# A change to a kernel

A Trainium2 kernel in raw Bass. Each change is traced through the code before it is run; then its result is given, and at the end why.

## The inputs

The reference program's inputs, by name, type and shape:

~~~text
x: float32 [625, 512]
src: int32 [10000]
dst: int32 [10000]
edge_attr_64: float32 [10000, 64]
edge_weight: float32 [10000]
node_vec1: float32 [625, 1]
L0_gnn_W_e: float32 [8, 512, 64]
L0_gnn_W_r: float32 [8, 512, 64]
L0_gnn_a: float32 [8, 320]
L0_ffn_w_gate: float32 [1408, 512]
L0_ffn_w_up: float32 [1408, 512]
L0_ffn_w_down: float32 [512, 1408]
L1_gnn_Wm: float32 [512, 256]
L1_gnn_bm: float32 [256]
L1_gnn_W1: float32 [512, 128]
L1_gnn_b1: float32 [128]
L1_gnn_gamma: float32 [128]
L1_gnn_beta: float32 [128]
L1_gnn_W2: float32 [128, 512]
L1_gnn_b2: float32 [512]
L1_ffn_gate_w: float32 [512, 8]
L1_ffn_W1: float32 [8, 512, 64]
L1_ffn_W2: float32 [8, 64, 512]
L1_ffn_W3: float32 [8, 512, 64]
L2_gnn_Ws: float32 [3, 576, 512]
L2_gnn_bs: float32 [3, 512]
L2_gnn_gammas: float32 [3, 512]
L2_gnn_betas: float32 [3, 512]
L2_ffn_Wg: float32 [512, 8]
L2_ffn_W1: float32 [8, 512, 64]
L2_ffn_b1: float32 [8, 64]
L2_ffn_W2: float32 [8, 64, 512]
L2_ffn_b2: float32 [8, 512]
L3_gnn_f_w1: float32 [64, 16]
L3_gnn_f_b1: float32 [16]
L3_gnn_f_w2: float32 [16, 16]
L3_gnn_f_b2: float32 [16]
L3_gnn_s1_w: float32 [4, 16, 512]
L3_gnn_s1_b: float32 [4, 512]
L3_gnn_b1_w: float32 [4, 16, 512]
L3_gnn_b1_b: float32 [4, 512]
L3_gnn_wq: float32 [4, 512, 512]
L3_gnn_bq: float32 [4, 512]
L3_gnn_wk: float32 [4, 512, 512]
L3_gnn_bk: float32 [4, 512]
L3_gnn_wv: float32 [4, 512, 512]
L3_gnn_bv: float32 [4, 512]
L3_gnn_wo: float32 [4, 512, 512]
L3_gnn_bo: float32 [4, 512]
L3_gnn_s2_w: float32 [4, 16, 512]
L3_gnn_s2_b: float32 [4, 512]
L3_gnn_b2_w: float32 [4, 16, 512]
L3_gnn_b2_b: float32 [4, 512]
L3_gnn_m_w1: float32 [4, 512, 512]
L3_gnn_m_b1: float32 [4, 512]
L3_gnn_m_w2: float32 [4, 512, 512]
L3_gnn_m_b2: float32 [4, 512]
L3_ffn_gate_w: float32 [8, 512]
L3_ffn_biases: float32 [8]
L3_ffn_w1: float32 [8, 512, 1024]
L3_ffn_w3: float32 [8, 512, 1024]
L3_ffn_w2: float32 [8, 1024, 512]
L3_ffn_sw1: float32 [512, 1024]
L3_ffn_sw3: float32 [512, 1024]
L3_ffn_sw2: float32 [1024, 512]
~~~

## The kernel

This version passes the check below. Parts that the changes do not touch are left out, as marked.

~~~python
from contextlib import ExitStack, contextmanager
import numpy as np
import concourse.bass as bass
from concourse import mybir
F32, F32R, BF16, I16, I32, U32 = (mybir.dt.float32, mybir.dt.float32r, mybir.dt.bfloat16,
                                  mybir.dt.int16, mybir.dt.int32, mybir.dt.uint32)
ALU, ACT, AX = mybir.AluOpType, mybir.ActivationFunctionType, mybir.AxisListType
N, E, D = 625, 10000, 512
P, NT = 125, 5
ET = E // P
GROUPS = ET // 4
CHUNKS = GROUPS // 2
PAIR_ROWS = 128 * 3053
K4 = D // 128
HEADS0, DH0 = 8, 64
HEADS3 = 4
BLOCKS = 4
# ... lines 18 to 22 left out
STEPS = 10
MARKS = ET // STEPS
# ... lines 25 to 32 left out
SHARED_1 = NT + 2 * SLOTS_X
LAST_UNIT = SHARED_1 + NT
# ... lines 35 to 40 stand in the diff
R_END = 4736
class Tally:
    def __init__(self, engine):
        self.engine, self.count, self.turn, self.per, self.base = engine, {}, None, {}, {}
    def add(self, sem, n=1):
        self.count[sem.name] = self.count.get(sem.name, 0) + n
        return self.now(sem)
    def now(self, sem):
        c = self.count.get(sem.name, 0)
        if self.turn is None:
            return c
        return self.turn * self.per.get(sem.name, 0) + c
# ... lines 53 to 55 left out
        self.turn, self.per, before = turn, per, dict(self.count)
# ... lines 57 to 115 left out
def bcast(row, at, n, parts):
    return row[bass.ds(at, n)].partition_broadcast(parts)
class Slot:
    def __init__(self, ap, filled, taken):
        self.ap, self.filled, self.taken = ap, filled, taken
class Slots:
    def __init__(self, slots, tally):
        self.slots, self.tally, self.turn = slots, tally, {"T": 0, "W": 0, "N": 0}
# ... lines 124 to 127 left out
        before = None if first else self.tally.now(s.filled)
        return s, self.tally.add(s.filled), before
    def skip(self, **kinds):
        for kind, n in kinds.items():
            for _ in range(n):
                self.next(kind)
    def align(self):
        self.turn = {"T": 0, "W": 0, "N": 0}
def program(nc, a, out, loops):
    ctx = ExitStack()
    def sb(name, shape, dt=F32):
        return ctx.enter_context(nc.sbuf_tensor(name, shape, dt))
# ... lines 140 to 142 left out
    def sem(name):
        return ctx.enter_context(nc.semaphore(name))
# ... lines 145 to 149 left out
    with ctx:
        X = sb("X", [128, NT, D])
        Y = sb("Y", [128, NT, D])
        HRT_LOW = passing("HRT_LOW", [128, 4, N + 1], F32R)
        XT = sb("XT", [128, K4 * N + 4])[:, 0:K4 * N].rearrange("p (c n) -> p c n", c=K4)
        with nc.sbuf_tensor("WR_left", [128, 2 * K4 * D], F32):
            LEFT = passing("LEFT", [128, 2, 2, 4, P], F32R)
        WR = sb("WR", [128, 2, 3, K4 * D])
# ... lines 158 to 170 left out
        MODW = sb("MODW", [128, 4, D])
        BR = sb("BR", [128, 3, D])
        CS = sb("CS", [128, C_END])
        PC = sb("PC", [128, 3 * K4 * BLOCKS])
        FW = sb("FW", [64, 16 + 128 + 1])
        FB2 = sb("FB2", [128, 1])
# ... lines 177 to 191 left out
        IDST_ROWS = sb("IDST", [128, ET], U32)
        IDST = IDST_ROWS[0:P, :]
        SIDX = sb("SIDX", [128, ET], U32)
        FS_ROWS = sb("FS", [128, 9 * ET])
        FS = FS_ROWS[0:P, :].rearrange("p (r e) -> p r e", r=9)
# ... lines 197 to 199 left out
        U = sb("U", [P, NT, HEADS0])
        UP = sb("UP", [P, NT, HEADS0, 2])
        SH = sb("SH", [P, 2, HEADS0, 2])
        SLOPES = sb("SLOPES", [P, 2])
# ... lines 204 to 212 stand in the diff
        UVT = sb("UVT", [128, 3, 4 * HEADS0])
        HT_, XL_, PT_, KT_, V_, PR_ = 0, 2500, 5060, 8185, 10745, 13305
# ... lines 215 to 217 left out
        with nc.sbuf_tensor("AR_parts", [128, HR_], F32):
            HR = passing("HR", [128, NT, HEADS0, 2, DH0], F32R)
# ... lines 220 to 224 left out
        def view(at, parts, *shape, dt=F32):
            n = 1
            for s in shape:
                n *= s
            words = n if dt in (F32, I32, U32) else (n + 1) // 2
            v = AR[0:parts, at:at + words]
            if dt != F32:
                v = v.bitcast(dt)[:, 0:n]
            if len(shape) == 1:
                return v
            names = "abc"[:len(shape)]
            return v.rearrange(f"p ({' '.join(names)}) -> p {' '.join(names)}",
                               **{k: s for k, s in zip(names[1:], shape[1:])})
# ... lines 238 to 242 left out
        V = view(V_, P, NT, D)
        PRB = view(PR_, P, NT, N)
        ROWS = view(PR_, P, R_END)
        HOT = [HOT0, HOT1]
        IDB = [view(12696 + 2000 * b, 128, 2, 1000, dt=I32) for b in range(2)]
        APART = [view(16696 + 250 * b, P, 4 * P, dt=BF16) for b in range(4)]
        SAME = [view(500 * b, P, MARKS, P, dt=BF16) for b in range(2)]
        THIRD = WR[:, 0, 2, :]
        SRC_ROWS, DST_ROWS = (THIRD[0:ET, P * i:P * (i + 1)].bitcast(I32) for i in range(2))
        WEIGHT_ROWS, KEYT, EXP_ROWS = (THIRD[0:ET, P * i:P * (i + 1)] for i in range(2, 5))
        V3 = THIRD[:, 640:1024].rearrange("p (c n) -> p c n", c=K4)
# ... lines 254 to 259 stand in the diff
              for b in range(4)]
        ZB = YF[0:P, 2276:2532].bitcast(BF16)
        FIRST = WR[:, 0, 0, :]
# ... lines 263 to 268 left out
        SUMS_IN = [MODW[0:P, 1:4, :].rearrange("p a b -> p (a b)")[:, 0:2 * N].rearrange(
            "p (q c) -> p q c", c=2), BR[0:P, :, :].rearrange("p a b -> p (a b)")[:, 0:2 * N].rearrange(
            "p (q c) -> p q c", c=2)]
        TWICE = BR[0:1, 1:3, :].rearrange("p a b -> p (a b)")
# ... lines 273 to 295 left out
        SP0 = [view(HT_ + 625 * b, P, N) for b in range(4)]
        PTS = [view(HR_ + 2 * NT * D + 5000 + 625 * b, P, NT, P) for b in range(2)]
        SG = [view(PT_ + 625 * b, 128, N) for b in range(2)]
        ROW = [view(PT_ + 1250 + 512 * b, P, D) for b in range(2)]
        MF = view(KT_, P, NT, 256)
        HB = view(V_, P, NT, 128)
        HBT = view(V_ + 640, 128, N)
        GE = [[view(PT_ + 1250 + 512 * (2 * b + i), P, D) for i in range(2)] for b in range(2)]
        EMB = view(PT_, 64, N)
        EMN = view(PT_ + 625, 64, N)
        EMR = view(PT_ + 1250, 64, N)
# ... lines 307 to 313 stand in the diff
        SCL = [[WR[:, 0, 1, 1024 + D * b:1024 + D * (b + 1)] for b in range(2)]] + 2 * [
            [BR[:, 1 + b, :] for b in range(2)]]
        ID = CS[:, C_ID:C_ID + 128]
        SEL = CS[0:8, C_SEL:C_SEL + D]
        def wm(s, j, n=D):
            return WR[:, s, j, :].rearrange("p (c n) -> p c n", c=K4)[:, :, 0:n]
        PS = ctx.enter_context(nc.psum_tensor("PS", [128, 8 * BANK], F32))
        slots = {}
        for kind, at, size in (("T", 0, BANK), ("W", 2 * BANK, 2 * BANK), ("N", 6 * BANK, BANK)):
            slots[kind] = [Slot(PS[:, at + k * size:at + (k + 1) * size], sem(f"filled_{kind}{k}"),
# ... lines 324 to 327 left out
        x_in, consts_in, index_in, arow_in, small_in = map(sem, (
            "x_in", "consts_in", "index_in", "arow_in", "small_in"))
        loaded = [sem("weights_in_0"), sem("weights_in_1")]
# ... lines 331 to 333 left out
        vector_step = sem("vector_step")
        start_done = sem("pool_constants")
# ... lines 336 to 341 stand in the diff
        weighed_ready = sem("weighed_ready")
        scattered = sem("scores_scattered")
        sums_scattered = [sem(f"sums_scattered_{b}") for b in range(2)]
        clear_row_ready, sums_cleared = sem("clear_row_ready"), sem("sums_cleared")
        scores_cleared = sem("scores_cleared")
        keys_ready, totals_ready = sem("keys_ready"), sem("totals_ready")
# ... lines 348 to 391 left out
        def loads(sp):
            n = Tally("sp")
            sp.dma_start(CS[:, :], a["consts"]).then_inc(consts_in, 16)
            for lo, hi in zip(WIDE_ROWS, WIDE_ROWS[1:]):
                sp.dma_start(X[lo:hi, :, :], a["x"].rearrange("(t p) d -> p t d", p=P)[lo:hi])\
                  .then_inc(x_in, 16)
            batch = [0]
            def load(mats):
# ... lines 400 to 403 left out
                for dst, src in mats:
                    sp.dma_start(dst, src).then_inc(loaded[k % 2], 16)
                    landed[k % 2] += 16
            def mat(s, j, name, at=None):
# ... lines 408 to 413 stand in the diff
                    sp.dma_start(IDB[j % 2][:, r, :], bcast(ids, 1000 * j, 1000, 128))\
                      .then_inc(ids_in[j % 2], 16)
# ... lines 416 to 420 left out
            for b in range(2):
                sp.dma_start(pair_sums[b].rearrange("(p q) c -> p (q c)", p=128)
                             .rearrange("p (a q) -> p a q", a=2),
                             FLAT[1].unsqueeze(1).broadcast_to([128, 2, 3053])).then_inc(sums_cleared, 16)
            edge_ids(0)
            edge_ids(1)
# ... lines 427 to 432 stand in the diff
            for g in range(4):
                edge_rows(g)
# ... lines 435 to 468 left out
            sp.dma_start(ROWS, bcast(a["rows"], 0, R_END, P)).then_inc(rows_in, 16)
# ... lines 470 to 482 left out
            def mlp_rows(i):
# ... lines 484 to 486 left out
                sp.dma_start(BR[0:P, 2, :], bcast(a["brow"], i * 3 * D + 2 * D, D, P)).then_inc(br2_in, 16)
            sp.dma_start(EMN, bcast(a["noise"], 0, N, 64)).then_inc(noise_in, 16)
            sp.wait_ge(mod_split, 1)
            for q in range(4):
                sp.dma_start(x_slots[512 * q:512 * (q + 1), :].rearrange("(p s) d -> p s d", p=128),
                             MODW[:, :, :]).then_inc(slots_zeroed, 16)
            sp.dma_start(x_slots[2048:2048 + 128, :], MODW[:, 0, :]).then_inc(slots_zeroed, 16)
            sp.wait_ge(slots_zeroed, 16 * 5)
            k0 = batch[0]
            with sp.Fori(0, BLOCKS) as i:
# ... lines 497 to 499 left out
                for j in range(3):
                    sp.dma_start(WR[:, 1, j, :], a["qkv"][bass.ds(i * 3 + j, 1)].rearrange(
                        "a p n -> (a p) n")).then_inc(loaded[1], 16)
# ... lines 503 to 505 left out
                for j in range(3):
                    sp.dma_start(WR[:, 0, j, :], a["omm"][bass.ds(i * 3 + j, 1)].rearrange(
                        "a p n -> (a p) n")).then_inc(loaded[0], 16)
# ... lines 509 to 549 left out
        def _(sp):
            loads(sp)
            for t in range(NT):
                sp.wait_ge(out_ready, t + 1)
                sp.dma_start(out[P * t:P * (t + 1), :], X[0:P, t, :]).then_inc(out_done, 16)
            sp.wait_ge(out_done, 16 * NT)
        @block.tensor
        def _(pe):
            n = Tally("pe")
            psum = Slots(slots, n)
            mm = nc.tensor.matmul
            def fill(kind):
                s, _, before = psum.next(kind)
                if before is not None:
                    pe.wait_ge(s.taken, before)
                return s
            def weights(s, mats):
                pe.wait_ge(loaded[s], n.add(loaded[s], 16 * mats))
            def weights_done():
                pe.drain().then_inc(weights_used, 1)
            def wide(s, parts, terms, lhs, rhs):
                for c0, c1 in ((0, MAIN), (MAIN, N)):
                    for k in range(terms):
                        last = mm(s.ap[0:parts, c0:c1], lhs(k), rhs(k)[:, c0:c1],
                                  start=(k == 0), stop=(k == terms - 1))
                last.then_inc(s.filled, 1)
# ... lines 576 to 579 left out
            def tile(t):
                return slice(P * t, P * (t + 1))
# ... lines 582 to 591 left out
            def transpose_y():
                turn_y(y_ready)
            def all_taken(kinds):
                for kind in kinds:
                    for s in slots[kind]:
                        pe.wait_ge(s.taken, n.now(s.filled))
# ... lines 598 to 609 left out
            def project_narrow(w, t, cols=D, extra=()):
                s = fill("N")
                narrow(s, cols, list(extra) + [(XT[:, k, tile(t)], w[:, k, 0:cols]) for k in range(K4)])
            pe.wait_ge(consts_in, 16)
            pe.wait_ge(start_done, 9)
            s = fill("N")
            pe.wait_ge(layer_ready, n.add(layer_ready))
            nc.tensor.transpose(s.ap[0:1, 0:ET], SM[0:ET, 0:1], ID[0:ET, 0:ET]).then_inc(s.filled, 1)
            s = fill("N")
            pe.wait_ge(layer_ready, n.add(layer_ready))
            mm(s.ap[0:ET, 0:1], ONES[0:1, 0:ET], SM[0:1, 1:2], start=True, stop=True).then_inc(s.filled, 1)
# ... lines 621 to 638 stand in the diff
                s = fill("W")
                for keys, taken in marked:
                    pe.wait_ge(keys.taken, taken)
                for k in range(MARKS):
                    last = mm(s.ap[0:P, 4 * k:4 * k + 4], SAME[i % 2][:, k, :], CWP[:, MARKS * i + k, :],
                              start=True, stop=True)
                last.then_inc(s.filled, 1)
            for i in range(STEPS):
                marked = [keys_of_tiles(2 * i), keys_of_tiles(2 * i + 1)]
                if i:
                    totals(i - 1, before)
                before = marked
# ... lines 651 to 670 stand in the diff
            def zero(banks):
                for at, size in banks:
                    mm(PS[0:128, at:at + size], ZB[:, 0:128], ZB[:, 0:size], start=True,
                       stop=False, skip_group_check=True)
            def close(banks):
                for at, size in banks:
                    last = mm(PS[0:128, at:at + size], ZB[:, 0:128], ZB[:, 0:size], start=False,
# ... lines 678 to 721 left out
            def quantized(u):
                for k, (j, c, width) in enumerate(groups_of(u)):
                    g = fill("T")
                    pe.wait_ge(absw_ready, n.add(absw_ready))
                    mm(g.ap[:, 0:width], ONES[:, :], AW[u][k % 2][:, 0:width], start=True, stop=True)\
                        .then_inc(g.filled, 1)
                    yield
            left_at = []
            def left(u):
                if u == 0:
                    pe.wait_ge(uv_ready, 3)
                if u >= 2 * NT:
                    return
                t, q = divmod(u, 2)
                s = fill("T")
                for h in range(4):
                    last = mm(s.ap[:, P * h:P * (h + 1)], SPREAD[:, 4 * q + h, :],
                              HRT[4 * q + h][:, tile(t)].bitcast(F32), start=True, stop=True)
                last.then_inc(s.filled, 1)
                left_at.append((s, n.now(s.filled)))
            def raw(k):
                u, h = divmod(k, 4)
# ... lines 744 to 851 left out
            for t in range(NT):
                s = fill("T")
                pe.wait_ge(layer_ready, n.add(layer_ready))
                nc.tensor.transpose(s.ap[:, 0:P], HB[:, t, :], ID[0:P, 0:P]).then_inc(s.filled, 1)
# ... lines 856 to 861 left out
            pe.wait_ge(small_in, 16 * SMALLS)
# ... lines 863 to 902 left out
            pe.wait_ge(s.taken, n.now(s.filled))
# ... lines 904 to 1012 left out
            def down(k):
# ... lines 1014 to 1016 left out
                n, rows = sum_of(k), rows_of(k)
# ... lines 1018 to 1066 left out
        def _(act):
            n = Tally("act")
            psum = Slots(slots, n)
            fn = nc.scalar.activation
            def take(kind):
                s, k, _ = psum.next(kind)
                act.wait_ge(s.filled, k)
                return s
            def tile(t):
                return slice(P * t, P * (t + 1))
# ... lines 1077 to 1098 stand in the diff
                    fn(XT[:, :, tile(t)], s.ap[:, 0:4 * P].rearrange("p (c n) -> p c n", c=K4), ACT.Copy)\
                        .then_inc(s.taken, 1)
# ... lines 1101 to 1107 left out
            for t in range(NT):
                s = take("N")
                fn(HR[0:P, t, :, 0, :], s.ap[0:P, :].rearrange("p (h d) -> p h d", d=DH0), ACT.Copy)
                fn(Y[0:P, t, :], s.ap[0:P, :], ACT.Copy).then_inc(s.taken, 1)
# ... lines 1112 to 1123 stand in the diff
                    act.wait_ge(ids_in[g // 2 % 2], 32 * (g // 4 + 1))
                if q >= 4:
# ... lines 1126 to 1141 left out
            act.wait_ge(weights_used, 1)
            apart(0)
# ... lines 1144 to 1149 stand in the diff
                        apart(q + 1)
                    from_hot(q)
                    if k == 0:
# ... lines 1153 to 1155 left out
                        fn(S1[g % PARTS][:, :, 0:64], ER[g % 4], ACT.Copy).then_inc(high_ready, 1)
                    if k == 2:
                        act.wait_ge(edge_read, g + 1)
                        fn(S1[g % PARTS][:, :, 64:128], ERR[b], ACT.Copy).then_inc(middle_ready, 1)
                    if k == 4:
                        act.wait_ge(last_ready, g + 1)
                        fn(S2[g % PARTS][:, :, 0:64], ERR[b], ACT.Copy).then_inc(low_ready, 1)
# ... lines 1163 to 1177 left out
            fn(EA2[0:65, :], PS[0:65, 4 * BANK:4 * BANK + N], ACT.Copy).then_inc(graph_taken, 1)
            done = [0]
            def quantized(u, late=False):
# ... lines 1181 to 1188 left out
                act.wait_ge(loaded[(u + 1) % 2], n.now(loaded[(u + 1) % 2]) + 48)
# ... lines 1190 to 1215 left out
            def bent(k):
# ... lines 1217 to 1220 left out
                fn(BENT[k % 4], SP0[k % 4], ACT.Relu, bias=U[:, t, h:h + 1]).then_inc(bent_ready, 1)
# ... lines 1222 to 1227 left out
            def turned_head(k):
                act.wait_ge(heads_turned, k + 1)
                fn(PTS[k % 2], TURNED[:, :, 0:P], ACT.Copy).then_inc(heads_taken, 1)
            HEADS_ALL = NT * HEADS0
            left(0)
            left(1)
            for k in range(4):
                bent(k)
                if k:
                    exp_scores(k - 1)
            act.wait_ge(uv_ready, 3)
            ahead = quantized(0, late=True)
            turned_head(0)
            for k in range(HEADS_ALL):
                if k + 3 < HEADS_ALL:
                    exp_scores(k + 3)
# ... lines 1244 to 1254 left out
            for s in slots["N"]:
                act.wait_ge(s.filled, n.now(s.filled))
            psum.align()
            def ffn_unit(chunks=K4, scaled=False, between=lambda: None):
# ... lines 1259 to 1267 left out
                if scaled:
                    for t in range(NT):
                        s = take("T")
                        fn(CT8[:, tile(t)], s.ap[0:8, 0:P], ACT.Copy).then_inc(s.taken, 1)
# ... lines 1272 to 1285 left out
            for f in range(4):
                s = take("W")
                fn(HT[:, f, :], s.ap[:, 0:N], ACT.Copy).then_inc(s.taken, 1)
            psum.skip(N=NT)
            for t in range(NT):
                s = take("T")
                fn(HBT[:, tile(t)], s.ap[:, 0:P], ACT.Copy).then_inc(s.taken, 1)
# ... lines 1293 to 1302 left out
            for l in range(3):
                for f in range(K4):
                    s = take("W")
                    fn(HT[:, f, :], s.ap[:, 0:N], ACT.Copy).then_inc(s.taken, 1)
# ... lines 1307 to 1326 left out
            act.wait_ge(small_in, 16 * SMALLS)
            fn(ZC, s.ap[0:16, 0:N], ACT.Silu, bias=FW[0:16, 144:145]).then_inc(s.taken, 1)
            s = take("W")
            act.wait_ge(emb_ready, 2)
            fn(COND4[:, :], s.ap[:, 0:N], ACT.Identity, bias=FB2[:, 0:1]).then_inc(s.taken, 1)
            act.wait_ge(s.taken, n.now(s.filled))
            fn(CONDR[:, :], COND4[:, :], ACT.Copy).then_inc(cond_rounded, 1)
            psum.align()
            def round_weights(j, rows_in_):
                act.wait_ge(rows_in_, n.add(rows_in_, 64))
                fn(MODR[:, :, :], MODW[:, j:j + 2, :], ACT.Copy).then_inc(mod_rounded, 1)
            with act.Fori(0, BLOCKS) as i, n.loop(i, BLOCKS, loops, "block"):
# ... lines 1339 to 1342 left out
                for h in range(HEADS3):
                    psum.skip(W=1)
                    s = take("W")
                    fn(KT[:, h, :], s.ap[:, 0:N], ACT.Identity,
                       bias=PC[:, bass.ds(i * 12 + 4 + h, 1)]).then_inc(s.taken, 1)
# ... lines 1348 to 1356 left out
                for h in range(HEADS3):
# ... lines 1358 to 1371 left out
                    fn(XT[:, h, :], s.ap[:, 0:N], ACT.Copy).then_inc(s.taken, 1)
                psum.skip(N=NT, W=NT)
                transpose_y()
                for m in range(K4):
                    s = take("W")
                    fn(HT[:, m, :], s.ap[:, 0:N], ACT.Relu,
                       bias=PC[:, bass.ds(i * 12 + 8 + m, 1)]).then_inc(s.taken, 1)
# ... lines 1379 to 1386 left out
            def turned_copy(n, dst, rows):
                act.wait_ge(turned, n + 1)
                fn(dst[:, :, 0:rows], bank(n % 2, 128, K4 * rows).rearrange("p (c n) -> p c n", c=K4),
                   ACT.Copy).then_inc(turned_taken, 1)
# ... lines 1391 to 1394 left out
            for k in range(LAST_UNIT + 1):
# ... lines 1396 to 1409 left out
                if k and not is_shared(k - 1) and (k - 1 - ROUTED_0) % 2 == 1:
# ... lines 1411 to 1414 left out
                    fn(YO[s % 2], bank(6 + sum_of(k - 1) % 2, ROWS_A_SLOT), ACT.Copy).then_inc(sum_copied, 1)
        @block.gpsimd
        def _(pool):
# ... lines 1418 to 1430 left out
            def inverse_roots(tiles=range(NT)):
                for t in tiles:
                    pool.wait_ge(var_ready, n.add(var_ready))
# ... lines 1434 to 1439 stand in the diff
                if m % MARKS == 0:
                    pool.wait_ge(totals_ready, m // MARKS + 1)
# ... lines 1442 to 1454 left out
                    in_=TS[:, m % SCORES_AHEAD, :], in_offset=None).then_inc(scattered, 16)
# ... lines 1456 to 1461 stand in the diff
                for k, (j, c, width) in enumerate(groups_of(u)):
                    w = wm((u + 1) % 2, j)[:, c, 0:width]
# ... lines 1464 to 1547 left out
        def _(dve):
# ... lines 1549 to 1551 left out
            def take(kind):
                s, k, _ = psum.next(kind)
                dve.wait_ge(s.filled, k)
                return s
            def step(ins):
                ins.then_inc(vector_step, 1)
                dve.wait_ge(vector_step, n.add(vector_step))
# ... lines 1559 to 1564 left out
            def tile(t):
                return slice(P * t, P * (t + 1))
            def stats(t, src):
                step(v.bn_stats(ST[:, t, :], src))
                carry()
                step(v.bn_aggr(MV[:, t, :], ST[:, t, :]))
                v.tensor_scalar(VE[:, t:t + 1], MV[:, t, 1:2], 1e-5, None, ALU.add).then_inc(var_ready, 1)
# ... lines 1572 to 1574 left out
            def norm_y(t):
                norm(t, Y[0:P, t, :], X[0:P, t, :]).then_inc(y_ready, 1)
                n.add(y_ready)
            def followed(first, second):
                for t in range(NT + 1):
                    if t < NT:
                        first(t)
                    if t:
                        second(t - 1)
            def add_to_stream(t, s, scalar=None, dst=X):
# ... lines 1585 to 1590 left out
                dve.wait_ge(s.taken, n.now(s.filled))
            v.memset(FLAT[1], 0.0).then_inc(clear_row_ready, 1)
            v.memset(FLAT[0], NEG).then_inc(clear_row_ready, 1)
# ... lines 1594 to 1621 stand in the diff
            dve.wait_ge(s.taken, n.now(s.filled))
            step(v.tensor_copy(CWP[:, :, 1], FS[:, 0, :]))
            step(v.tensor_tensor(FS[:, 5, :], FS[:, 0, :], CWP[:, :, 1], ALU.subtract))
# ... lines 1625 to 1633 stand in the diff
                    for k in range(4):
                        m = 4 * q + k
                        last = v.scalar_tensor_tensor(
                            SAME[i % 2][:, m % MARKS, :], s.ap[0:P, P * k:P * (k + 1)], FS[:, 2, m:m + 1],
                            CS[0:P, C_TRI:C_TRI + P], ALU.is_equal, ALU.mult)
                    last.then_inc(s.taken, 1)
                dve.wait_ge(s.taken, n.now(s.filled))
                at = slice(MARKS * i, MARKS * (i + 1))
                step(v.tensor_reduce(FS[:, 3, at], SAME[i % 2], AX.X, ALU.max))
                step(v.tensor_tensor(FS[:, 8, at], FS[:, 3, at], FS[:, 4, at], ALU.mult))
                step(v.tensor_tensor(SIDX[0:P, at], FS[:, 8, at], FS[:, 2, at], ALU.add))
            def total(i):
                at = slice(MARKS * i, MARKS * (i + 1))
                s = take("W")
                found = s.ap[0:P, 0:4 * MARKS].rearrange("p (m c) -> p m c", c=4)
                step(v.tensor_reduce(FS[:, 5, at], found[:, :, 1:4], AX.X, ALU.add))
# ... lines 1650 to 1659 stand in the diff
                s, k, _ = psum.next("N")
                dve.wait_ge(s.taken, k)
# ... lines 1662 to 1689 stand in the diff
                    dve.wait_ge(ids_in[g // 2 % 2], 32 * (g // 4 + 1))
                dve.wait_ge(from_ready, q + 1)
                v.scalar_tensor_tensor(
                    HOT[g % 2][0:P, k, :], IDB[g // 2 % 2][0:P, 1, 500 * (g % 2):500 * (g % 2 + 1)],
                    NODE[:, 0, k:k + 1], FROM[q % 4], ALU.is_equal, ALU.subtract).then_inc(hot_built, 1)
            def weighed(m):
                dve.wait_ge(diff_taken, m + 1)
                v.tensor_tensor(Z[m % 4], Z[m % 4], MODW[0:P, 0, :], ALU.mult).then_inc(weighed_ready, 1)
            def scored(m):
# ... lines 1699 to 1701 left out
                v.tensor_reduce(TS[0:P, m % SCORES_AHEAD, :], Z[m % 4].rearrange("p (h d) -> p h d", d=DH0),
                                AX.X, ALU.add).then_inc(score_ready, 1)
# ... lines 1704 to 1741 left out
                v.tensor_tensor(G[:, t, :], one[:, :, 1], two[:, :, 1], ALU.add).then_inc(sums_merged, 1)
            for g in range(GROUPS + 1):
                m = 4 * (g - 1)
                hots(g, (0, 1))
                high_rest(g)
                tile_scores(m)
                hots(g, (2, 3))
                middle_rest(g)
                onehot(m)
# ... lines 1751 to 1764 left out
            for lo in (0, DH0):
                rows = slice(lo, lo + DH0)
                v.tensor_tensor(
# ... lines 1768 to 1770 left out
                    ALU.mult).then_inc(uv_ready, 1)
            psum.skip(T=2 * NT)
            def left(u):
# ... lines 1774 to 1777 left out
                v.tensor_tensor(LEFT[:, u % 2, 1, :, :], s.ap[:, 0:4 * P].rearrange("p (h n) -> p h n", h=4),
                                LEFT[:, u % 2, 0, :, :].bitcast(F32), ALU.subtract).then_inc(s.taken, 1)
# ... lines 1780 to 1814 left out
            def add_heads(t):
# ... lines 1816 to 1824 left out
                dve.wait_ge(s.taken, n.now(s.filled))
# ... lines 1826 to 1856 left out
            def ffn_unit(chunks=K4, scaled=None, scalar=None, after=None, between=lambda: None):
# ... lines 1858 to 1867 left out
                if scaled:
                    dve.wait_ge(b.taken, n.now(b.filled))
# ... lines 1870 to 1898 left out
            def hidden(t):
# ... lines 1900 to 1902 left out
                dve.wait_ge(s.taken, n.now(s.filled))
# ... lines 1904 to 1930 left out
            def logits():
# ... lines 1932 to 1934 left out
                dve.wait_ge(s.taken, n.now(s.filled))
            def softmax_of_two():
                v.tensor_tensor(TW[:, :, 0], M8[:, :, 1], M8[:, :, 0], ALU.subtract).then_inc(negmax_ready, 1)
# ... lines 1938 to 1949 left out
            def normed(t):
                norm(t, XL[:, t, :], X[0:P, t, :]).then_inc(layer_ready, 1)
# ... lines 1952 to 1973 left out
            v.memset(MODW[:, :, :], 0.0).then_inc(mod_split, 1)
# ... lines 1975 to 1992 left out
            for t in range(NT + 1):
                if t < NT:
                    if t >= 2:
                        dve.wait_ge(y_ready, n.now(y_ready))
# ... lines 1997 to 2027 left out
            def split_weights(j):
                dve.wait_ge(mod_rounded, n.add(mod_rounded))
                v.tensor_tensor(MODR[64:128, :, :], MODW[64:128, j:j + 2, :],
                                MODR[64:128, :, :].bitcast(F32), ALU.subtract).then_inc(mod_split, 1)
            def modulated_norm(t):
                if True:
# ... lines 2034 to 2038 left out
                    dve.wait_ge(s.taken, n.now(s.filled))
                    v.tensor_copy(SM[:, 4:5], SM[:, 3:4]).then_inc(y_ready, 1)
                    n.add(y_ready)
            with dve.Fori(0, BLOCKS) as i, n.loop(i, BLOCKS, loops, "block"):
# ... lines 2043 to 2053 left out
                def maxima(h):
                    probs = G if h % 2 == 0 else PRB
                    for t in range(NT):
# ... lines 2057 to 2061 left out
                        dve.wait_ge(s.taken, n.now(s.filled))
# ... lines 2063 to 2112 left out
            v.tensor_scalar(HOME, CS[:, C_I8:C_I8 + 8], float(ROWS_A_SLOT), None, ALU.mult).then_inc(tables_ready, 1)
# ... lines 2114 to 2116 left out
            dve.wait_ge(small_in, 16 * SMALLS)
# ... lines 2118 to 2185 left out
            for k in range(LAST_UNIT + 1):
                if k < LAST_UNIT:
                    rows, b = rows_of(k), k % 2
# ... lines 2189 to 2285 left out
~~~

## The check

Each version is built for the chip and then run in the instruction-level simulator with its race detector on. The run must end, and the outputs must be finite and agree with the reference within bounds. A version can fail by a data race, a semaphore race, a deadlock, NaN or inf, wrong values, a read of memory that it has not written, or a refusal by the build. The simulator fills memory that was never written with NaN and refuses most reads of bytes that still belong to an earlier tile.

## Change 1, to the kernel above

~~~diff
--- before.py
+++ after.py
@@ -35,6 +35,7 @@
 RING = 14
 HOTS = 4
 PARTS = 3
+ROWS_FILL = STEPS // 2 + 1
 C_ID, C_TRI, C_I8, C_FREQ, C_SHIFT, C_FRAC, C_DUMP, C_SEL = 0, 128, 253, 261, 262, 263, 264, 265
 C_END = C_SEL + D
 R_BM, R_B1, R_G1, R_BE1, R_B2, R_G2, R_BE2, R_FB1 = 0, 256, 384, 512, 640, 1152, 2688, 4224
@@ -204,9 +205,8 @@
         BENT_SPARE = sb("BENT_SPARE", [P, N])
         VROW = sb("VROW", [96, N], BF16)
         PRODUCT = sb("PRODUCT", [128, HEADS0])
-        PICK = sb("PICK", [96, HEADS0], BF16)
+        PICK = sb("PICK", [96, 32], BF16)
         HM = sb("HM", [P, 2, 4, HEADS0])
-        UV = sb("UV", [128, K4, 16])
         WG = sb("WG", [128, 3, K4, 8])
         BI = sb("BI", [P, 8])
         TWOS = sb("TWOS", [8, P])
@@ -254,6 +254,11 @@
         FROM = [THIRD[0:P, 1024 + 250 * b:1274 + 250 * b].bitcast(BF16) for b in range(4)]
         Z = [WR[0:P, 0, 1, D * b:D * (b + 1)] for b in range(4)]
         REST = G_ROWS[0:96, 0, :]
+        NODE_ROWS = BENT_SPARE[0:96, :]
+        KEY_PARTS = [THIRD[0:ET, 1024 + 64 * r:1087 + 64 * r].bitcast(BF16)[:, 0:P] for r in range(3)]
+        KEY_REST = THIRD[0:ET, 1216:1216 + P]
+        KEYS = view(17696, 96, 3, P, dt=BF16)
+        TERMS = [WR[:, 1, k, :].rearrange("p (c n) -> p c n", c=K4) for k in range(3)]
         YF = Y[:, :, :].rearrange("p a b -> p (a b)")
         OD = [YF[0:P, 313 * b:313 * (b + 1)].bitcast(BF16)[:, 0:N] for b in range(HOTS)]
         ER = [YF[0:P, 1252 + 256 * b:1252 + 256 * (b + 1)].rearrange("p (a b) -> p a b", a=4)
@@ -307,7 +312,6 @@
         ZC = view(PT_ + 1875, 16, N)
         COND4 = EA2
         CT8 = view(V_, 8, N)
-        WTMP = view(HT_, 128, K4, D)
         ROW0 = [FIRST[:, D * b:D * (b + 1)] for b in range(4)]
         AW = [ROW0[0:2]] + 2 * [[MODW[:, b, :] for b in range(2)]]
         SGN = [ROW0[2:4]] + 2 * [[MODW[:, 2 + b, :] for b in range(2)]]
@@ -336,6 +340,7 @@
         var_ready, rstd_ready = sem("var_ready"), sem("rstd_ready")
         y_ready = sem("y_ready")
         uv_ready, hr_split = sem("uv_ready"), sem("hr_split")
+        terms_ready, row_part_ready = sem("terms_ready"), sem("row_part_ready")
         ids_in = [sem(f"edge_ids_in_{b}") for b in range(2)]
         apart_ready, from_ready, hot_built = sem("apart_ready"), sem("from_ready"), sem("hot_built")
         diff_filled, diff_taken, score_ready = sem("diff_filled"), sem("diff_taken"), sem("score_ready")
@@ -408,6 +413,11 @@
                 src = a[name] if at is None else a[name][at]
                 return WR[:, s, j, :], src
             load([mat(0, 1, "W_r"), mat(0, 0, "W_e")])
+            sp.dma_start(IDST[:, :], a["dst_p"].bitcast(U32)).then_inc(arow_in, 16)
+            for b in range(2):
+                sp.dma_start(TWICE.rearrange("p (h b d) -> p h b d", h=HEADS0, b=2)[:, :, b, :],
+                             bcast(a["arow"], 3 * D, D, 1).rearrange("p (h d) -> p h d", d=DH0))\
+                  .then_inc(arow_in, 16)
             def edge_ids(j):
                 for r, name in enumerate(("src_p", "dst_p")):
                     ids = a[name].rearrange("p e -> (p e)")
@@ -427,6 +437,15 @@
             sp.dma_start(pair_scores.rearrange("(p q) h -> p (q h)", p=128)
                          .rearrange("p (a q) -> p a q", a=8),
                          FLAT[0].unsqueeze(1).broadcast_to([128, 8, 3053])).then_inc(scores_cleared, 16)
+            for j in range(3):
+                sp.dma_start(WG[:, j], a[f"gate_{j}"].rearrange("p (c n) -> p c n", c=K4))\
+                  .then_inc(small_in, 16)
+            sp.dma_start(BI[:, :], bcast(a["biases"], 0, 8, P)).then_inc(small_in, 16)
+            sp.dma_start(PC[:, :], a["columns"]).then_inc(small_in, 16)
+            sp.dma_start(FW[:, 0:16], a["f_w1"]).then_inc(small_in, 16)
+            sp.dma_start(FW[0:16, 16:145], a["f_w2"]).then_inc(small_in, 16)
+            sp.dma_start(FB2[:, :], a["f_b2x4"]).then_inc(small_in, 16)
+            sp.wait_ge(uv_ready, 1)
             load([mat(1, 0, "gate", 0), mat(1, 1, "up", 0), mat(1, 2, "down", 0)])
             sp.wait_ge(hr_split, NT)
             sp.wait_ge(apart_ready, 1)
@@ -621,18 +640,20 @@
             s = fill("N")
             pe.wait_ge(keys_ready, 1)
             nc.tensor.transpose(s.ap[0:P, 0:ET], KEYT, ID[0:ET, 0:ET]).then_inc(s.filled, 1)
+            transpose_y()
             s = fill("N")
             pe.wait_ge(exp_ready, n.add(exp_ready))
             nc.tensor.transpose(s.ap[0:P, 0:ET], EXP_ROWS, ID[0:ET, 0:ET]).then_inc(s.filled, 1)
-            transpose_y()
             weights(0, 2)
             we, wr = wm(0, 0), wm(0, 1)
             def keys_of_tiles(q):
                 s = fill("T")
+                if q == 0:
+                    pe.wait_ge(keys_ready, 2)
                 for k in range(4):
-                    m = 4 * q + k
-                    last = mm(s.ap[0:P, P * k:P * (k + 1)], ID[0:ET, m:m + 1].broadcast_to([ET, P]),
-                              KEYT, start=True, stop=True)
+                    part, row = divmod(4 * q + k, 32)
+                    last = mm(s.ap[0:P, P * k:P * (k + 1)], PICK[:, row:row + 1].broadcast_to([96, P]),
+                              KEYS[:, part, :], start=True, stop=True)
                 last.then_inc(s.filled, 1)
                 return s, n.now(s.filled)
             def totals(i, marked):
@@ -651,20 +672,21 @@
                 project_narrow(wr if i < NT else we, i % NT)
             totals(STEPS - 1, before)
             pe.wait_ge(uv_ready, 1)
-            s = fill("N")
-            for t in range(NT):
-                for k in range(K4):
-                    last = mm(s.ap[0:P, 8 * t:8 * t + 8], XT[:, k, tile(t)], UV[:, k, 0:8],
-                              start=(k == 0), stop=(k == K4 - 1))
-            last.then_inc(s.filled, 1)
-            s = fill("W")
-            wide(s, 96, K4, lambda k: V3[:, k, :], lambda k: XT[:, k, :])
+            rows = fill("W")
+            wide(rows, 96, K4, lambda k: V3[:, k, :], lambda k: XT[:, k, :])
+            rows_at = n.now(rows.filled)
             weights_done()
             s = fill("N")
-            pe.wait_ge(arow_in, 80)
+            pe.wait_ge(arow_in, 96)
             for h in range(HEADS0):
                 last = mm(s.ap[:, h:h + 1], TWICE[:, 128 * h:128 * (h + 1)], ONES[0:1, 0:1],
                           start=True, stop=True)
+            last.then_inc(s.filled, 1)
+            s = fill("N")
+            pe.wait_ge(rows.taken, rows_at)
+            for t in range(NT):
+                last = nc.tensor.transpose(s.ap[0:P, 16 * t:16 * (t + 1)], NODE_ROWS[0:16, tile(t)],
+                                           ID[0:16, 0:16])
             last.then_inc(s.filled, 1)
             all_taken("N")
             ea = [(2 * BANK, MAIN), (3 * BANK, TAIL), (4 * BANK, MAIN), (5 * BANK, TAIL)]
@@ -1077,22 +1099,10 @@
             for rows, name in ((SRC_ROWS, "src_p"), (DST_ROWS, "dst_p"), (WEIGHT_ROWS, "edge_weight")):
                 act.dma_start(rows, a[name].rearrange("p e -> (p e)").rearrange("(m q) -> m q", q=P))\
                    .then_inc(index_in, 16)
-            act.dma_start(IDST[:, :], a["dst_p"].bitcast(U32)).then_inc(index_in, 16)
             act.dma_start(MODW[:, 1:3, :], bcast(a["arow"], 0, 2 * D, 128).rearrange(
                 "p (a b) -> p a b", a=2)).then_inc(arow_in, 16)
             act.dma_start(MODW[:, 0, :], bcast(a["arow"], 2 * D, D, 128)).then_inc(arow_in, 16)
-            for b in range(2):
-                act.dma_start(TWICE.rearrange("p (h b d) -> p h b d", h=HEADS0, b=2)[:, :, b, :],
-                              bcast(a["arow"], 3 * D, D, 1).rearrange("p (h d) -> p h d", d=DH0))                   .then_inc(arow_in, 16)
             act.dma_start(BR[:, 0, :], bcast(a["arow"], 4 * D, D, 128)).then_inc(arow_in, 16)
-            for j in range(3):
-                act.dma_start(WG[:, j], a[f"gate_{j}"].rearrange("p (c n) -> p c n", c=K4))\
-                   .then_inc(small_in, 16)
-            act.dma_start(BI[:, :], bcast(a["biases"], 0, 8, P)).then_inc(small_in, 16)
-            act.dma_start(PC[:, :], a["columns"]).then_inc(small_in, 16)
-            act.dma_start(FW[:, 0:16], a["f_w1"]).then_inc(small_in, 16)
-            act.dma_start(FW[0:16, 16:145], a["f_w2"]).then_inc(small_in, 16)
-            act.dma_start(FB2[:, :], a["f_b2x4"]).then_inc(small_in, 16)
             def transpose_y():
                 for t in range(NT):
                     s = take("T")
@@ -1112,12 +1122,18 @@
             for t in range(NT):
                 s = take("N")
                 fn(HE[:, t, :], s.ap[0:P, :], ACT.Copy).then_inc(s.taken, 1)
-            psum.skip(T=ET // 4, W=STEPS + 1)
-            s = take("N")
-            fn(U[:, :, :], s.ap[0:P, 0:8 * NT].rearrange("p (t h) -> p t h", t=NT), ACT.Copy)\
-                .then_inc(s.taken, 1)
+            psum.skip(T=ET // 4, W=STEPS)
+            s = take("W")
+            fn(NODE_ROWS, s.ap[0:96, 0:N], ACT.Copy)
+            fn(VROW[:, :], s.ap[0:96, 0:N], ACT.Copy).then_inc(s.taken, 1)
+            act.wait_ge(s.taken, n.now(s.filled))
             s = take("N")
             fn(PRODUCT[:, :], s.ap[:, 0:HEADS0], ACT.Copy).then_inc(s.taken, 1)
+            s = take("N")
+            fn(U[:, :, :], s.ap[0:P, 0:16 * NT].rearrange("p (t c) -> p t c", t=NT)[:, :, 8:16], ACT.Copy)\
+                .then_inc(s.taken, 1)
+            act.wait_ge(s.taken, n.now(s.filled))
+            act.wait_ge(uv_ready, 1)
             def apart(q):
                 g, k = divmod(q, NT)
                 if k == 0 and g % 2 == 0:
@@ -1144,6 +1160,14 @@
             for g in range(GROUPS):
                 b = g % 2
                 m = 4 * (g - 1)
+                if g == 2:
+                    act.wait_ge(terms_ready, 4)
+                    for r in (1, 2):
+                        fn(VROW[32 * r:32 * (r + 1), :], REST[32 * r:32 * (r + 1), :], ACT.Copy)\
+                            .then_inc(row_part_ready, 1)
+                if g == 3:
+                    act.wait_ge(terms_ready, 5)
+                    fn(VROW[64:96, :], REST[64:96, :], ACT.Copy).then_inc(row_part_ready, 1)
                 for k in range(NT):
                     q = NT * g + k
                     if q + 1 < NT * GROUPS:
@@ -1434,6 +1458,20 @@
                     g.tensor_tensor(RSTD[:, t:t + 1], VE[:, t:t + 1], HALF[:, :], ALU.pow)\
                         .then_inc(rstd_ready, 1)
             inverse_roots()
+            pool.wait_ge(arow_in, 96)
+            pool.wait_ge(loaded[0], 32)
+            for k, (w, r) in enumerate(((0, MODW[:, 1, :]), (1, BR[:, 0, :]), (0, MODW[:, 2, :]))):
+                g.tensor_tensor(TERMS[k], wm(0, w), r.unsqueeze(1).broadcast_to([128, K4, D]), ALU.mult)\
+                 .then_inc(terms_ready, 1)
+            def rest_of_rows(step):
+                if step == 0:
+                    rows = slots["W"][STEPS % 2]
+                    pool.wait_ge(rows.taken, ROWS_FILL)
+                    g.tensor_tensor(REST, NODE_ROWS, VROW[:, :], ALU.subtract).then_inc(terms_ready, 1)
+                else:
+                    pool.wait_ge(row_part_ready, 2)
+                    g.tensor_tensor(REST[64:96, :], REST[64:96, :], VROW[64:96, :], ALU.subtract)\
+                     .then_inc(terms_ready, 1)
             def add_sums(m):
                 if m == 0:
                     pool.wait_ge(sums_cleared, 32)
@@ -1456,6 +1494,8 @@
             for m in range(ET + LEAD):
                 if m < ET:
                     add_sums(m)
+                if m in (20, 28):
+                    rest_of_rows((m - 20) // 8)
                 if m >= LEAD:
                     put_scores(m - LEAD)
             def signed(u):
@@ -1594,28 +1634,41 @@
             v.memset(TS[:, :, :], 0.0)
             v.memset(CW[:, :, :], 0.0)
             v.memset(CWP[:, :, 0:1], 1.0)
+            v.memset(KEYS, 0.0)
             step(v.memset(V3, 0.0))
             dve.wait_ge(start_done, 9)
-            dve.wait_ge(index_in, 64)
+            dve.wait_ge(index_in, 48)
             v.scalar_tensor_tensor(KEYT, SRC_ROWS, float(N), DST_ROWS, ALU.mult, ALU.add).then_inc(keys_ready, 1)
             v.reduce_max(SM[0:ET, 0:1], WEIGHT_ROWS, AX.X).then_inc(layer_ready, 1)
+            dve.wait_ge(keys_ready, 1)
+            step(v.tensor_copy(KEY_PARTS[0], KEYT))
+            step(v.tensor_tensor(KEY_REST, KEYT, KEY_PARTS[0], ALU.subtract))
             s = take("N")
             v.reduce_max(SM[0:1, 2:3], s.ap[0:1, 0:ET], AX.X).then_inc(s.taken, 1)
             dve.wait_ge(s.taken, n.now(s.filled))
             v.tensor_scalar(SM[0:1, 1:2], SM[0:1, 2:3], 0.0, None, ALU.max).then_inc(layer_ready, 1)
             n.add(layer_ready, 2)
+            step(v.tensor_copy(KEY_PARTS[1], KEY_REST))
+            step(v.tensor_tensor(KEY_REST, KEY_REST, KEY_PARTS[1], ALU.subtract))
             s = take("N")
             v.tensor_scalar(SM[0:ET, 3:4], s.ap[0:ET, 0:1], -1.0, None, ALU.mult).then_inc(s.taken, 1)
-            v.tensor_copy(FS[:, 1, :], IDST[:, :])
+            step(v.tensor_copy(KEY_PARTS[2], KEY_REST))
             dve.wait_ge(consts_in, 16)
+            for r in range(3):
+                v.tensor_copy(PICK[32 * r:32 * (r + 1), :], CS[32 * r:32 * (r + 1), C_ID + 32 * r:C_ID + 32 * (r + 1)])
+                for part, rows in ((0, 32), (1, 32), (2, 16)):
+                    last = v.tensor_copy(KEYS[32 * r:32 * r + rows, part, :],
+                                         KEY_PARTS[r][32 * part:32 * part + rows, :])
+            last.then_inc(keys_ready, 1)
             step(v.tensor_copy(SIDX[:, :], CS[:, C_DUMP:C_DUMP + 1].broadcast_to([128, ET])))
-            for r in range(3):
-                v.tensor_copy(PICK[32 * r:32 * (r + 1), :], CS[32 * r:32 * (r + 1), C_ID + 32 * r:C_ID + 32 * r + 8])
             s = take("N")
             v.tensor_copy(FS[:, 2, :], s.ap[0:P, 0:ET]).then_inc(s.taken, 1)
             dve.wait_ge(s.taken, n.now(s.filled))
             step(v.tensor_scalar(FS[:, 4, :], FS[:, 2, :], -1.0, CS[0:P, C_DUMP:C_DUMP + 1],
                                  ALU.mult, ALU.add))
+            dve.wait_ge(x_in, 32)
+            followed(lambda t: stats(t, X[0:P, t, :]), norm_y)
+            psum.skip(T=NT)
             n.add(exp_ready)
             s = take("N")
             v.tensor_copy(FS[:, 0, :], s.ap[0:P, 0:ET]).then_inc(s.taken, 1)
@@ -1625,9 +1678,8 @@
             step(v.tensor_copy(CWP[:, :, 2], FS[:, 5, :]))
             step(v.tensor_tensor(FS[:, 5, :], FS[:, 5, :], CWP[:, :, 2], ALU.subtract))
             step(v.tensor_copy(CWP[:, :, 3], FS[:, 5, :]))
-            dve.wait_ge(x_in, 32)
-            followed(lambda t: stats(t, X[0:P, t, :]), norm_y)
-            psum.skip(T=NT)
+            dve.wait_ge(arow_in, 96)
+            v.tensor_copy(FS[:, 1, :], IDST[:, :])
             def mark(i):
                 for q in (2 * i, 2 * i + 1):
                     s = take("T")
@@ -1650,10 +1702,22 @@
                 v.tensor_scalar(CW[0:P, at, 0], found[:, :, 0], 1.0, None, ALU.add).then_inc(s.taken, 1)
                 dve.wait_ge(s.taken, n.now(s.filled))
                 v.tensor_tensor(CW[0:P, at, 1], FS[:, 5, at], FS[:, 0, at], ALU.add).then_inc(totals_ready, 1)
+            def node_terms(k):
+                dve.wait_ge(terms_ready, k + 1)
+                step(v.tensor_reduce(UVT[:, k, :], TERMS[k].rearrange("p c (h d) -> p (c h) d", d=DH0),
+                                     AX.X, ALU.add))
+                if k < 2:
+                    return
+                part = [UVT[:, j, :].rearrange("p (c h) -> p c h", c=K4) for j in range(3)]
+                for r in range(3):
+                    v.tensor_tensor(V3[:, :, 32 * r:32 * r + 8], part[2], part[1], ALU.add)
+                v.tensor_tensor(V3[:, :, 8:16], part[0], part[1], ALU.subtract).then_inc(uv_ready, 1)
             for i in range(STEPS):
                 mark(i)
                 if i:
                     total(i - 1)
+                if 5 <= i < 8:
+                    node_terms(i - 5)
                 if i < NT:
                     continue
                 t = i - NT
@@ -1662,28 +1726,7 @@
                 v.tensor_tensor(HR[0:P, t, :, 1, :], Y[0:P, t, :].rearrange("p (h d) -> p h d", d=DH0),
                                 HR[0:P, t, :, 0, :].bitcast(F32), ALU.subtract).then_inc(hr_split, 1)
             total(STEPS - 1)
-            psum.skip(N=NT)
-            dve.wait_ge(arow_in, 80)
-            dve.wait_ge(loaded[0], 32)
-            for k, (w, r) in enumerate(((0, MODW[:, 1, :]), (1, BR[:, 0, :]), (0, MODW[:, 2, :]))):
-                step(v.tensor_tensor(WTMP, wm(0, w), r.unsqueeze(1).broadcast_to([128, K4, D]),
-                                     ALU.mult))
-                step(v.tensor_reduce(UVT[:, k, :], WTMP.rearrange("p c (h d) -> p (c h) d", d=DH0),
-                                     AX.X, ALU.add))
-            part = [UVT[:, k, :].rearrange("p (c h) -> p c h", c=K4) for k in range(3)]
-            for r in range(3):
-                v.tensor_tensor(V3[:, :, 32 * r:32 * r + 8], part[2], part[1], ALU.add)
-            v.tensor_tensor(UV[:, :, 0:8], part[0], part[1], ALU.subtract).then_inc(uv_ready, 1)
-            psum.skip(N=2)
-            s = take("W")
-            dve.wait_ge(sums_cleared, 32)
-            step(v.tensor_copy(VROW[:, :], s.ap[0:96, 0:N]))
-            v.tensor_tensor(REST, s.ap[0:96, 0:N], VROW[:, :], ALU.subtract).then_inc(s.taken, 1)
-            dve.wait_ge(s.taken, n.now(s.filled))
-            v.tensor_copy(VROW[32:64, :], REST[32:64, :])
-            step(v.tensor_copy(VROW[64:96, :], REST[64:96, :]))
-            step(v.tensor_tensor(REST[64:96, :], REST[64:96, :], VROW[64:96, :], ALU.subtract))
-            v.tensor_copy(VROW[64:96, :], REST[64:96, :])
+            psum.skip(N=NT + 2, W=1)
             def hot(q):
                 g, k = divmod(q, NT)
                 if k == 0 and g % 2 == 0:
~~~

### Trace

1. The hunks, in order.
 - `ROWS_FILL = STEPS // 2 + 1`: 6.
 - `PICK` grows from [96, 8] to [96, 32] bf16; `UV` goes.
 - New aliases: `NODE_ROWS` on `BENT_SPARE`, `KEY_PARTS` and `KEY_REST` in `THIRD`, `KEYS` in AR, `TERMS` on `WR[:, 1, k]`. `WTMP` goes.
 - New semaphores `terms_ready` and `row_part_ready`.
 - SP takes over the IDST, TWICE and small loads, and waits on `uv_ready` before the slot-1 weights.
 - PE: `transpose_y` moves up, keys become bf16 matmuls, U comes from transposes of `NODE_ROWS`.
 - Act loses those DMAs, takes the W fill, and writes VROW parts at g = 2 and 3.
 - Pool forms `TERMS` and `REST`.
 - DVE splits keys, runs `node_terms` at i = 5..7, and loses the UV and VROW block.

2. Space and aliases. `KEYS` has 375 bf16 = 188 words, 17696..17883. `APART` ends at 16696+1000 = 17696, so they only touch; `IDB` ends at 16696. `ROWS` already reaches 13305+4736 = 18041, so the view is inside AR. In `THIRD`, EXP_ROWS ends at 625 and V3 occupies 640..1023. The key parts occupy 1024..1214 (63 words hold 126 bf16, 125 used), and KEY_REST 1216..1340. These overlap `FROM` (1024..2023). Does Act write FROM early? `act.wait_ge(uv_ready, 1)` precedes `apart`, and DVE has finished with the key parts by then. Closed.

3. Are the split keys exact? The largest key is below 625·625 = 390625, under 2^19. Three bf16 parts cover it, and each copy and subtract is under `step`. Tile m = 0 gives part 0, row 0; m = 37 gives part 1, row 5; m = 79 gives part 2, row 15. `PICK` has ones at rows row, 32+row and 64+row, so the contraction over 96 adds the three parts of tile m in fp32. Part 2 writes 16 rows per band; rows 16..31 stay zero from `v.memset(KEYS, 0.0)`, so no unwritten memory enters. Copies start at partitions 0, 32 or 64. `PICK` columns 0..7 equal the old ones, so indexing by head is unchanged.

4. Order of the keys. `KEYT` raises `keys_ready` to 1, the last KEYS copy to 2. Only these two printed increments exist, both DVE's in program order; `if q == 0: pe.wait_ge(keys_ready, 2)` covers PICK too. The first of the two cannot meet the second wait.

5. Does moving `transpose_y` stall anything? DVE now takes N for FS 2, runs stats and `norm_y`, then takes N for FS 0. PE's order is key transpose, y turns, exponent transpose. These agree. Act's call order in that place is partly left out; Act computed exponents ahead of its y turns if the earlier order ran, which still fits.

6. `arow_in`: SP adds 16 for IDST and 32 for TWICE, Act 16+16+16. The sum is 96, and the printed waiters (PE, Pool, DVE) ask for 96, so no partial meaning is possible. As the Trainium skill's DMA page states, only full counts prove landing. `index_in` falls from 64 to 48 for three loads. `small_in` stays 3+5 loads.

7. `TERMS`: Pool writes k = 0, 1, 2 after `arow_in` 96 and `loaded[0]` 32. DVE waits k+1 and reduces under `step`. Could the gate weights overwrite TERMS? SP's `sp.wait_ge(uv_ready, 1)` comes before that load, and `uv_ready` follows the last reduction. Pool's reads of slot 0 precede `uv_ready`, hence PE's `weights_done`. Pool touches only SBUF here and in `REST`.

8. Slot counts. PE's totals make ten W fills, turns 0..9; `rows` is turn 10, slot 0, sixth fill there. Act skips W=10 and takes it; DVE skips W=1. `slots["W"][STEPS % 2]` is slot 0 and ROWS_FILL = 6 matches. For N: ten projections, PRODUCT, U. Act takes ten and then two; DVE passes NT in the loop and skips NT+2. They agree.

9. U. V3 columns 8..15 hold part 0 minus part 1, as UV did; rows 8..15 of the product are U, and PICK's first eight columns ignore them. PE waits `rows.taken` 6 before reading NODE_ROWS, which Act wrote before its incrementing copy. The [16, 125] transposes land at 16t, and `[:, :, 8:16]` selects U. Sound.

10. VROW refinement. Pool at m = 20 waits taken 6, writes REST (after `sums_cleared` 32 in `add_sums(0)`), and raises `terms_ready` to 4. Act writes bands 1 and 2, `row_part_ready` 2; Pool at m = 28 subtracts band 2, `terms_ready` 5; Act writes it. Same values as the removed block.

11. Can that chain deadlock? Act stops at g = 2 until Pool reaches m = 20, after `put_scores(19 - LEAD)`. If only tiles 0..2 are scored by then, LEAD must be at least 17; at g = 3, tiles 0..6 allow `27 - LEAD` ≤ 6, so at least 21. LEAD's value and `add_sums`' scatter waits are left out. Nothing printed shows it too small; open risk.

12. Does PE overwrite total(9)? It sits in W slot 1, banks 4 and 5, which `ea` zeroes. Formerly `uv_ready` came after `total(STEPS - 1)`; now it comes at i = 7, so that order is gone. Printed lines show only `all_taken("N")`. However, the old code also needed some wait for DVE's own read of `rows` in W slot 0 before banks 2 and 3 were zeroed, and that read came after total(9) on DVE. A wait on later DVE work, or on all W slots, would cover slot 1 too. The `zero` calls and their waits are left out; this stays a doubt, not a finding.

13. Weighing. No printed line yields a certain fault. The riskiest new access is the zeroing of banks 4 and 5 against total(9), a possible race, followed by the LEAD-dependent deadlock. The riskiest access that closes in print is TERMS under the gate load, closed by `sp.wait_ge(uv_ready, 1)`. The forecast is a pass, with a race as the main alternative.

Verdict before the run: it passes the check (chance of passing: 72 in 100).

### Result

The version failed with a data race.

~~~text
RaceCondition: Serialization hazard (Pool instruction with Q7 core 4 reading SBUF partitions 64-79 then Pool instruction with Q7 core 0 reading SBUF partitions 64-79): the earlier instruction completes at semaphore $149 >= 240 and engine Pool has only waited for $149 >= 224 when the current instruction issues; two Q7 cores both reading, or both writing, the same 16 SBUF partitions at the same time can corrupt data and hang the Pool engine (seen on trn2 hardware). Make the Pool engine wait for the earlier instruction's completion before it issues the current one.
Earlier instruction:
I-8740 :  PL DMACopy out=[dt.float32@pair_sums_0_set:[[2, 390784], [1, 2]]] in=[dt.float32@CW_set+56:[[160, 128], [1, 2]], dt.uint32@SIDX_set+28:[[80, 128], [1, 1]], R[Pool_last_index_8738]] queue=qPoolDynamic mode=Copy oob_is_err=True cce_op=AluOpType.add single_packet=False ant_dge_precooked=False  update:S[sums_scattered_0]+=16
Current instruction:
I-8742 :  PL TensorTensor wait:S[row_part_ready]>=2 out=[dt.float32@G_set+200000:[[3125, 32], [1, 625]]] in=[dt.float32@G_set+200000:[[3125, 32], [1, 625]], dt.bfloat16@VROW_set+40000:[[625, 32], [1, 625]]] op=AluOpType.subtract  update:S[terms_ready]++1
~~~

## Trying a fix

Both instructions are Pool's. The earlier is `add_sums(28)`: offset `SIDX_set+28`, and the fifteenth add on `sums_scattered_0` ends at 15 * 16 = 240; Pool had waited only for 224. Right after it, `rest_of_rows(1)` subtracts on `REST[64:96, :]`. A Pool compute instruction counts its Q7 cores from the operand's start partition, so core 0 reads partitions 64-79 while the DMA's core 4 may still read them. The change's subtraction on rows 64 to 95 set this off; the wait on `row_part_ready` does not cover `add_sums(28)`. A wait for 240 would cover this pair. Starting the subtraction at partition 0 matches every core to its own partitions, as in step 0. Rows 0 to 63 of `REST` are not read again before reuse, as far as printed. `TERMS` and step 0 already start at 0.

~~~diff
--- before.py
+++ after.py
@@ -1471,5 +1471,5 @@
                 else:
                     pool.wait_ge(row_part_ready, 2)
-                    g.tensor_tensor(REST[64:96, :], REST[64:96, :], VROW[64:96, :], ALU.subtract)\
+                    g.tensor_tensor(REST, REST, VROW[:, :], ALU.subtract)\
                      .then_inc(terms_ready, 1)
             def add_sums(m):
~~~

Cores 0 to 5 now read partitions 0 to 95 in their own sixteens, like the accepted step 0. The added rows are written memory; Act has finished reading `REST` rows 32 to 95 when `row_part_ready` reaches 2, and band 2 gets the same values. No count or space changes. The run already passed the zeroing of the `ea` banks and the wait at g = 2. Left-out later readers of `VROW` or `G` are the remaining risk, so a pass is likely. Chance of passing: 85 in 100.

The patched version passed the check.

The pass confirms that the subtraction started at partition 0 clears the reported hazard, and that the copy at g = 3 and the later readers run clean; the patched version was not run on a chip. This cures the fault: each core keeps to its own partitions, with no added wait, and the work stays on Pool. Its only cost is an added, needless subtraction on rows 0 to 63.

## Why change 1 failed

The rule that decides the case is the message's: two Q7 cores must not both be reading, or both be writing, the same 16 SBUF partitions at once. A Pool compute instruction counts its cores from its operand's start partition, and the Trainium skill's GPSIMD page adds that consecutive Pool instructions are not a barrier between cores. By the message the hazard was seen on trn2 hardware, where it can corrupt data and hang the Pool engine. Before the change the same subtraction ran on DVE, so no Pool cores met there.

The trace in hindsight. Step 10 went wrong. It followed "Pool at m = 28 subtracts band 2" for values and semaphores, and never set the instruction beside its Pool neighbours or asked which core reads which partitions. The loop prints `add_sums(m)` immediately before `rest_of_rows`, and the only wait in that branch is on `row_part_ready`. The call at m = 20 starts at partition 0, so only band 2 could clash.

Step 13 inherited the gap: neither of the accesses it ranked was the band 2 subtraction, and its forecast of a pass was wrong.

Step 11's possible deadlock through LEAD did not occur: the patched version keeps both Pool calls and their waits, and its run ended. Step 12's doubt about `total(9)` concerns lines the patch leaves alone, and no race was reported there. Its inference that the old code needed some wait was sound, since that kernel passes; what covers slot 1 is not printed.

To carry over. When work moves to Pool, compare each operand's start partition with that of the Pool instructions still in flight: a different start can give the same 16 partitions to another core, so either start the operand where the cores match or wait for the earlier instructions' completion.
